# First version of a fused graph-attention layer and top-2 mixture-of-experts layer, written as five hand-synchronised engine programs with routing through DRAM

A Trainium2 kernel in raw Bass, reviewed for correctness before it was run.

## The reference

~~~python
import numpy as np
import jax
import jax.numpy as jnp
def _softmax(x, axis=-1):
    return jax.nn.softmax(x, axis=axis)
def _gelu(x):
    return jax.nn.gelu(x, approximate=True)
def _silu(x):
    return jax.nn.silu(x)
def _sigmoid(x):
    return jax.nn.sigmoid(x)
def _layernorm(x, axis=-1, eps=1e-05):
    m = jnp.mean(x, axis=axis, keepdims=True)
    v = jnp.var(x, axis=axis, keepdims=True)
    return (x - m) / jnp.sqrt(v + eps)
def _scatter_add(tgt, idx, src, axis=0):
    return tgt.at[idx].add(src)
def _segment_sum(src, seg, n):
    return jax.ops.segment_sum(src, seg, n)
kernel_name = 'mk_adj_ffn_d1_adj_r2_3ca6a2'
def setup_inputs(seed: int=0):
    np.random.seed(seed)
    _w = jnp.asarray
    def _rec_inputs():
        import jax
        import jax.numpy as jnp
        _gk = jax.random.key(seed)
        x = -0.0002928 + 1 * jax.random.normal(jax.random.fold_in(_gk, 1), (128, 128, 128), jnp.float32)
        _a = jax.random.bernoulli(jax.random.fold_in(_gk, 2), 0.125, (128, 128))
        adj = _a.astype(jnp.int32)
        return (x, adj)
    x, adj = _rec_inputs()
    def _L0_gnn_setup():
        import jax, jax.numpy as jnp
        import numpy as np
        LEAKY_ALPHA = 0.2
        key = jax.random.key(seed)
        k1, k2, k3, k4 = jax.random.split(key, 4)
        B, N, Fin, Fout = (8, 1024, 128, 128)
        h = jax.random.normal(k1, (B, N, Fin), dtype=jnp.float32)
        adj = jax.random.randint(k2, (N, N), 0, 2, dtype=jnp.int32)
        W = jax.random.normal(k3, (Fin, Fout), dtype=jnp.float32) * (1.414 * (6.0 / (Fin + Fout)) ** 0.5)
        a = jax.random.normal(k4, (2 * Fout, 1), dtype=jnp.float32) * (1.414 * (6.0 / (2 * Fout + 1)) ** 0.5)
        return {'h': h, 'adj': adj, 'W': W, 'a': a}
    _L0_gnn_all = _L0_gnn_setup()
    _L0_gnn_in = {k: v for k, v in _L0_gnn_all.items() if k in ('W', 'a')}
    del _L0_gnn_all
    def _L0_ffn_setup():
        import jax, jax.numpy as jnp
        import numpy as np
        TOP_K = 2
        LN_EPS = 1e-05
        key = jax.random.key(seed)
        ks = jax.random.split(key, 8)
        B, S, D, E, H = (16, 512, 128, 8, 512)
        x = jax.random.normal(ks[0], (B, S, D), dtype=jnp.float32)
        Wr = jax.random.normal(ks[1], (D, E), dtype=jnp.float32) * 0.1
        br = jnp.zeros((E,), dtype=jnp.float32)
        ln_g = jnp.ones((E, D), dtype=jnp.float32)
        ln_b = jnp.zeros((E, D), dtype=jnp.float32)
        W1 = jax.random.normal(ks[2], (E, D, H), dtype=jnp.float32) * (1.0 / np.sqrt(D))
        b1 = jnp.zeros((E, H), dtype=jnp.float32)
        W2 = jax.random.normal(ks[3], (E, H, D), dtype=jnp.float32) * (1.0 / np.sqrt(H))
        b2 = jnp.zeros((E, D), dtype=jnp.float32)
        return {'x': x, 'Wr': Wr, 'br': br, 'ln_g': ln_g, 'ln_b': ln_b, 'W1': W1, 'b1': b1, 'W2': W2, 'b2': b2}
    _L0_ffn_all = _L0_ffn_setup()
    _L0_ffn_in = {k: v for k, v in _L0_ffn_all.items() if k in ('Wr', 'br', 'ln_g', 'ln_b', 'W1', 'b1', 'W2', 'b2')}
    del _L0_ffn_all
    return {'x': x, 'adj': adj, 'L0_gnn_W': _L0_gnn_in['W'], 'L0_gnn_a': _L0_gnn_in['a'], 'L0_ffn_Wr': _L0_ffn_in['Wr'], 'L0_ffn_br': _L0_ffn_in['br'], 'L0_ffn_ln_g': _L0_ffn_in['ln_g'], 'L0_ffn_ln_b': _L0_ffn_in['ln_b'], 'L0_ffn_W1': _L0_ffn_in['W1'], 'L0_ffn_b1': _L0_ffn_in['b1'], 'L0_ffn_W2': _L0_ffn_in['W2'], 'L0_ffn_b2': _L0_ffn_in['b2']}
def reference(x, adj, L0_gnn_W, L0_gnn_a, L0_ffn_Wr, L0_ffn_br, L0_ffn_ln_g, L0_ffn_ln_b, L0_ffn_W1, L0_ffn_b1, L0_ffn_W2, L0_ffn_b2):
    import jax
    import jax.numpy as jnp
    def _L0_gnn_ref(h, adj, W, a):
        import jax, jax.numpy as jnp
        import numpy as np
        LEAKY_ALPHA = 0.2
        Fout = W.shape[1]
        Wh = jnp.einsum('bnf,fo->bno', h, W)
        a1 = a[:Fout, 0]
        a2 = a[Fout:, 0]
        s_i = Wh @ a1
        s_j = Wh @ a2
        e = jax.nn.leaky_relu(s_i[:, :, None] + s_j[:, None, :], negative_slope=LEAKY_ALPHA)
        N = Wh.shape[1]
        mask = (adj > 0) | jnp.eye(N, dtype=bool)
        e = jnp.where(mask[None, :, :], e, -jnp.inf)
        attention = jax.nn.softmax(e, axis=-1)
        attention = jnp.nan_to_num(attention, nan=0.0)
        h_prime = jnp.einsum('bij,bjo->bio', attention, Wh)
        return jax.nn.elu(h_prime)
    def _L0_ffn_ref(x, Wr, br, ln_g, ln_b, W1, b1, W2, b2):
        import jax, jax.numpy as jnp
        import numpy as np
        TOP_K = 2
        LN_EPS = 1e-05
        B, S, D = x.shape
        N = B * S
        xt = x.reshape(N, D)
        logits = xt @ Wr + br
        probs = jax.nn.softmax(logits, axis=-1)
        top_p, top_idx = jax.lax.top_k(probs, TOP_K)
        weights = top_p / top_p.sum(axis=-1, keepdims=True)
        mu = xt.mean(axis=-1, keepdims=True)
        var = ((xt - mu) ** 2).mean(axis=-1, keepdims=True)
        xn = (xt - mu) * jax.lax.rsqrt(var + LN_EPS)
        xe = xn[None, :, :] * ln_g[:, None, :] + ln_b[:, None, :]
        h = jax.nn.gelu(jnp.einsum('end,edh->enh', xe, W1) + b1[:, None, :], approximate=False)
        y = jnp.einsum('enh,ehd->end', h, W2) + b2[:, None, :]
        y_tok = jnp.transpose(y, (1, 0, 2))
        sel = jnp.take_along_axis(y_tok, top_idx[:, :, None], axis=1)
        out = (weights[:, :, None] * sel).sum(axis=1)
        return out.reshape(B, S, D)
    x = x + _L0_gnn_ref(_layernorm(x, axis=-1), adj, L0_gnn_W, L0_gnn_a)
    x = x + _L0_ffn_ref(_layernorm(x, axis=-1), L0_ffn_Wr, L0_ffn_br, L0_ffn_ln_g, L0_ffn_ln_b, L0_ffn_W1, L0_ffn_b1, L0_ffn_W2, L0_ffn_b2)
    return x
_drawn_inputs = setup_inputs
def setup_inputs(seed=0):
    import zlib
    import numpy as np
    out = dict(_drawn_inputs(seed))
    spreads = {'L0_ffn_br': (0.0, 0.1),
     'L0_ffn_ln_g': (1.0, 0.2),
     'L0_ffn_ln_b': (0.0, 0.286),
     'L0_ffn_b1': (0.0, 0.288),
     'L0_ffn_b2': (0.0, 0.1)}
    factors = {}
    for name, (base, spread) in spreads.items():
        noise = np.random.default_rng([zlib.crc32(name.encode()), seed]).standard_normal(out[name].shape)
        drawn = base * np.exp(spread * noise) if base else spread * noise
        out[name] = jnp.asarray(drawn.astype(out[name].dtype))
    for name, factor in factors.items():
        out[name] = (out[name] * factor).astype(out[name].dtype)
    return out
~~~

## The kernel

A first version; none has passed the check yet.

The kernel computes a graph-attention residual and then a top-2 expert FFN residual, keeping all of x in SBUF. Phase A pipelines 32 groups of four batches through normalisation, attention, residual and routing. It scatters each token's fp16 high/low row, with its pair id and weight, into per-expert regions of DRAM. Phase B walks 136 tiles of 256 rows, picks each tile's expert weights by a register, and scatters the weighted results to `y_d`. A last pass adds the two expert outputs per token into `x1` and stores it.

~~~python
import concourse.bass as bass
from concourse import mybir
from contextlib import ExitStack
F32 = mybir.dt.float32
F16 = mybir.dt.float16
BF16 = mybir.dt.bfloat16
I32 = mybir.dt.int32
ALU = mybir.AluOpType
ACT = mybir.ActivationFunctionType
AXX = mybir.AxisListType.X
B, N, D = 128, 128, 128
E, H = 8, 512
HC = H // 128
GB = 4
NG = B // GB
CB = 8
BLK = 4 * GB
PAIRS = 2 * B * N
TP = 256
NT = PAIRS // TP + E
CAP = B * N + TP
ROW = D + 2
EPS = 1e-5
ROUTE = 19
SLOPE = 0.2
NEG = -1e30
WS = 64.0
def program(nc, x, adj, W, a, Wr, br, ln_g, ln_b, W1, b1, W2, b2, out):
    ctx = ExitStack()
    with ctx:
        def sb(name, shape, dt=F32):
            return ctx.enter_context(nc.sbuf_tensor(name, shape, dt))
        def sem(name):
            return ctx.enter_context(nc.semaphore(name))
        rows_d = nc.dram_tensor("rows_d", [E * CAP + TP, ROW], I32).ap()
        y_d = nc.dram_tensor("y_d", [PAIRS, D], F32).ap()
        ps = ctx.enter_context(nc.psum_tensor("ps", [128, 8, 512], F32))
        def bank(n):
            return ps[:, n, :].rearrange("p (b d) -> p b d", b=GB)
        ps_hT, ps_wh, ps_s, ps_pT, ps_att, ps_xT = (bank(n) for n in range(6))
        ps_l = ps[:, 6, 0:GB * E].rearrange("p (b e) -> p b e", e=E)
        ps_r = ps[:, 7, 0:BLK * E].rearrange("p (b e) -> p b e", e=E)
        ident = sb("ident", [128, 128])
        ident16 = sb("ident16", [128, 128], F16)
        ones_b = sb("ones_b", [128, 128], BF16)
        tri_b = sb("tri_b", [128, 128], BF16)
        ones2 = sb("ones2", [2, 128], F16)
        minus_half = sb("minus_half", [128, 2 * GB])
        rev = sb("rev", [128, E])
        ecap = sb("ecap", [128, E])
        ids = sb("ids", [128, B, 2], I32)
        pad = sb("pad", [128, ROW], I32)
        tile_no = sb("tile_no", [1, NT])
        iota_i = sb("iota_i", [128, 2 * E + NT], I32)
        zero8 = sb("zero8", [1, E])
        adj_i = sb("adj_i", [128, 128], I32)
        mask_bias = sb("mask_bias", [128, 128])
        w_gnn = sb("w_gnn", [128, 128])
        w_gnnT = sb("w_gnnT", [128, 128])
        small_rows = sb("small_rows", [64, 128])
        cols = sb("cols", [128, 64])
        wa = sb("wa", [128, 2])
        wa1_rep = sb("wa1_rep", [128, 128])
        wa2_rep = sb("wa2_rep", [128, 128])
        wr = sb("wr", [128, E])
        br_row = sb("br_row", [1, E])
        br_rep = sb("br_rep", [128, E])
        ones_row = sb("ones_row", [1, 128])
        g_ws = sb("g_ws", [128, E])
        w_stage = sb("w_stage", [128, 2, H])
        w1h = sb("w1h", [128, E * H], F16)
        w1l = sb("w1l", [128, E * H], F16)
        w2h = sb("w2h", [128, E * H], F16)
        w2l = sb("w2l", [128, E * H], F16)
        b1c = sb("b1c", [128, E * HC])
        b2_f = sb("b2_f", [1, E * D])
        b2_h = sb("b2_h", [1, E * D], F16)
        b2_l = sb("b2_l", [1, E * D], F16)
        b2_hl = sb("b2_hl", [2, E * D], F16)
        x1 = sb("x1", [128, B, D])
        xhl = sb("xhl", [128, 4, GB, 2 * D], F16)
        st1 = sb("st1", [128, 2, GB, 6])
        mv1 = sb("mv1", [128, 2, GB, 2])
        veps1 = sb("veps1", [128, 2, GB])
        rstd1 = sb("rstd1", [128, 2, GB])
        h = sb("h", [128, 2, GB, D])
        hT = sb("hT", [128, 2, GB, 128])
        wh = sb("wh", [128, 2, GB, D])
        e_sc = sb("e_sc", [128, 2, GB, 128])
        p = sb("p", [128, 2, GB, 128])
        nmx = sb("nmx", [128, 2, GB])
        sm = sb("sm", [128, 2, GB])
        rsm = sb("rsm", [128, 2, GB])
        pT = sb("pT", [128, 2, GB, 128])
        hp = sb("hp", [128, 2, GB, D])
        mn = sb("mn", [128, 2, GB, D])
        st2 = sb("st2", [128, 2, GB, 6])
        mv2 = sb("mv2", [128, 2, GB, 2])
        vq = sb("vq", [128, 2, 2 * GB])
        rec2 = sb("rec2", [128, 2, GB])
        rq = sb("rq", [128, 2, 2 * GB])
        rtot = sb("rtot", [128, 2, GB])
        unsc = sb("unsc", [128, 2, GB])
        xn = sb("xn", [128, 2, GB, D])
        xnT = sb("xnT", [128, 2, GB, 128])
        lg = sb("lg", [128, BLK, E])
        lg2 = sb("lg2", [128, BLK, E])
        eq = sb("eq", [128, BLK, E])
        top1 = sb("top1", [128, BLK])
        top2 = sb("top2", [128, BLK])
        pick = sb("pick", [128, 2, BLK])
        oh1 = sb("oh1", [128, BLK, E])
        oh2 = sb("oh2", [128, BLK, E])
        both = sb("both", [128, BLK, E], BF16)
        blk_sum = sb("blk_sum", [128, E])
        seen = sb("seen", [128, E])
        seen_b = sb("seen_b", [128, E], BF16)
        gap = sb("gap", [128, BLK])
        egap = sb("egap", [128, BLK])
        den = sb("den", [128, BLK])
        rk = sb("rk", [128, BLK, E])
        pos = sb("pos", [128, 2, BLK])
        meta = sb("meta", [128, 2, BLK, 2], I32)
        row_out = sb("row_out", [128, 2, 2, GB, ROW], I32)
        idx = sb("idx", [128, 2, 2 * GB], I32)
        til_i = sb("til_i", [1, E], I32)
        til = sb("til", [1, E])
        t0 = sb("t0", [1, E + 1])
        jump = sb("jump", [1, E])
        past = sb("past", [1, NT])
        rf = sb("rf", [1, NT])
        ef = sb("ef", [1, NT])
        tabs = sb("tabs", [1, 2 * NT + E], I32)
        row_in = sb("row_in", [128, 4, 2, ROW], I32)
        rT = sb("rT", [128, 2, 2 * TP], F16)
        hid = sb("hid", [128, 2, HC, TP])
        hid_h = sb("hid_h", [128, 2, HC, TP], F16)
        hid_l = sb("hid_l", [128, 2, HC, TP], F16)
        yw = sb("yw", [128, 2, 2, D])
        def sems(names):
            return {n: sem("s_" + n) for n in names.split()}
        S = sems("""const w_rows cols_T cols wT_T wT wa_mm wa reps prep w_staged w_hi w_lo b1_mm b1c b2_parts b2_moved
            x_in stats1 aggr1 veps1 rstd1 h hT_ps hT wh_ps wh s_ps e leaky nmx p pT_ps pT att_ps rsm hp mn ex
            elu x1 stats2 aggr2 vq_chain vq rq scales xn xn_hi xn_lo xT_ps xT l_ps l route gap egap both seen
            rank_ps idx rows1 rows2 cnt_ps tab_chain tab pads
            rT_ps rT up_ps gelu hid_hi hid_lo down_ps yw c_half c_sum stored""")
        s_scat = [sem(f"s_scat{n}") for n in range(2)]
        s_rows_in = [sem(f"s_rows_in{n}") for n in range(4)]
        s_y_out = [sem(f"s_y_out{n}") for n in range(2)]
        s_y_in = [sem(f"s_y_in{n}") for n in range(2)]
        def done(ins, name):
            ins.then_inc(S[name], 1)
        def wait(eng, s, v):
            if not (isinstance(v, int) and v <= 0):
                eng.wait_ge(S[s] if isinstance(s, str) else s, v)
        class Chain:
            def __init__(self, eng, name, base, steps):
                self.eng, self.name, self.base, self.left, self.n = eng, name, base, steps, 0
            def __call__(self, ins):
                self.n += 1
                ins.then_inc(S[self.name], 1)
                self.eng.wait_ge(S[self.name], self.base + self.n)
            def end(self):
                assert self.n == self.left, self.n
        def group(g):
            return not isinstance(g, int) or 0 <= g < NG
        def of(g, b=None):
            return bass.ds(g * GB, GB) if b is None else bass.ds(g * GB + b, 1)
        def x1_of(g, b):
            return x1[:, of(g, b), :].rearrange("p a d -> p (a d)")
        LOOP_A = 9
        TURNS_A = (NG - 3 - LOOP_A) // 4
        def phase_a(eng, slot):
            for s in range(-3, LOOP_A):
                slot(s, s % 4, (s - 5) // 4)
            with eng.Fori(0, TURNS_A) as i:
                for k in range(4):
                    slot(i * 4 + (LOOP_A + k), (LOOP_A + k) % 4, i + (LOOP_A - 5) // 4)
            for s in range(LOOP_A + 4 * TURNS_A, NG + 5):
                slot(s, s % 4, (s - 5) // 4)
        def routes(s, k):
            return k == 1 and not (isinstance(s, int) and s < 5)
        TURNS_B = (NT - 2 - 2) // 4
        def phase_b(eng, slot):
            for s in range(-2, 2):
                slot(s, s % 4)
            with eng.Fori(0, TURNS_B) as i:
                for k in range(4):
                    slot(i * 4 + (2 + k), (2 + k) % 4)
            for s in range(2 + 4 * TURNS_B, NT):
                slot(s, s % 4)
        def tile(t):
            return not isinstance(t, int) or 0 <= t < NT
        def ps_rT(q):
            return ps[:, q, 0:TP].bitcast(F16)
        def ps_up(q):
            return ps[:, 2 + 2 * q:4 + 2 * q, :].rearrange("p b (c t) -> p (b c) t", t=TP)
        def ps_y(q):
            return ps[:, 6 + q, 0:TP].rearrange("p (s d) -> p s d", s=2)
        def y_in(q):
            return (w1h, w1l)[q][:, :].bitcast(F32).rearrange("p (b d) -> p b d", b=CB)
        block = ctx.enter_context(nc.Block())
        @block.sync
        def _(sp):
            xv = x.rearrange("b n d -> n b d")
            def load_x(i):
                wait(sp, "x_in", i * 16)
                v = bass.ds(i * CB, CB)
                sp.dma_start(x1[:, v, :], xv[:, v, :]).then_inc(S["x_in"], 16)
            load_x(0)
            load_x(1)
            for dst, src in [(adj_i[:, :], adj), (w_gnn[:, :], W), (wr[:, :], Wr),
                             (br_row[:, :], br.rearrange("(o e) -> o e", o=1)),
                             (small_rows[0:32, :], b1.rearrange("e (c p) -> (e c) p", p=128)),
                             (small_rows[32:40, :], ln_g), (small_rows[40:48, :], ln_b),
                             (small_rows[48:50, :], a.rearrange("(r p) o -> r (p o)", r=2)),
                             (b2_f[:, :], b2.rearrange("(o e) d -> o (e d)", o=1))]:
                sp.dma_start(dst, src).then_inc(S["w_rows"], 16)
            for n in range(2 * E):
                wait(sp, "w_staged", 16 * n)
                wait(sp, "w_lo", n - 1)
                wait(sp, "b1_mm", n // 2 if n % 2 == 0 else 0)
                if n % 2 == 0:
                    src, dst = W1[n // 2], w_stage[:, 0, :]
                else:
                    src = W2[n // 2].rearrange("(c p) d -> p c d", p=128)
                    dst = w_stage[:, 1, :].rearrange("p (c d) -> p c d", c=HC)
                sp.dma_start(dst, src).then_inc(S["w_staged"], 16)
                if n in (5, 9):
                    load_x(2 if n == 5 else 3)
            wait(sp, "b2_parts", 2)
            sp.dma_start(b2_hl[0:1, :], b2_h[:, :]).then_inc(S["b2_moved"], 16)
            sp.dma_start(b2_hl[1:2, :], b2_l[:, :]).then_inc(S["b2_moved"], 16)
            with sp.Fori(4, B // CB) as i:
                load_x(i)
            wait(sp, "tab", 1)
            for q in range(2):
                wait(sp, s_scat[q], 128 * (NG // 2))
            no_pair = pad[:, :].rearrange("p (c r) -> p c r", c=1).to_broadcast([128, TP // 128, ROW])
            for e in range(E):
                n_e = sp.value_load(tabs[0:1, 2 * NT + e:2 * NT + e + 1], min_val=0, max_val=B * N)
                sp.dma_start(rows_d[bass.ds(n_e + e * CAP, TP), :].rearrange("(c p) r -> p c r", p=128),
                             no_pair).then_inc(S["pads"], 16)
            sp.dma_start(rows_d[E * CAP:E * CAP + TP, :].rearrange("(c p) r -> p c r", p=128),
                         no_pair).then_inc(S["pads"], 16)
            wait(sp, "pads", 16 * (E + 1))
            def load_rows(t, k):
                r = sp.value_load(tabs[0:1, bass.ds(t, 1)], min_val=0, max_val=E * CAP)
                sp.dma_start(row_in[:, k, :, :], rows_d[bass.ds(r, TP), :].rearrange("(c p) r -> p c r", p=128))\
                    .then_inc(s_rows_in[k], 16)
            for k in range(4):
                load_rows(k, k)
            with sp.Fori(1, NT // 4) as i:
                for k in range(4):
                    wait(sp, "rT_ps", i * 4 + (k - 3))
                    wait(sp, "yw", i * 4 + (k - 3))
                    wait(sp, s_y_out[k % 2], i * 64 + (16 * (k - k % 2) - 32))
                    load_rows(i * 4 + k, k)
            for q in range(2):
                wait(sp, s_y_out[q], 16 * NT)
            yv = y_d.rearrange("(b n k) d -> n b (k d)", n=N, k=2)
            ov = out.rearrange("b n d -> n b d")
            def load_y(c, q):
                sp.dma_start(y_in(q), yv[:, bass.ds(c * CB, CB), :]).then_inc(s_y_in[q], 16)
            def store(c):
                wait(sp, "c_sum", c + 1)
                v = bass.ds(c * CB, CB)
                sp.dma_start(ov[:, v, :], x1[:, v, :]).then_inc(S["stored"], 16)
            for q in range(2):
                load_y(q, q)
            with sp.Fori(0, B // CB // 2 - 1) as i:
                for q in range(2):
                    store(i * 2 + q)
                    load_y(i * 2 + (2 + q), q)
            for q in range(2):
                store(B // CB - 2 + q)
            wait(sp, "stored", 16 * (B // CB))
        @block.gpsimd
        def _(pool):
            for t, v in ((ident, 0.0), (tri_b, 1.0), (ones_b, 1.0), (ones2, 1.0), (ones_row, 1.0),
                         (minus_half, -0.5), (seen, 0.0), (zero8, 0.0)):
                done(pool.memset(t[:, :], v), "const")
            done(pool.memset(pad[:, 0:D], 0), "const")
            done(pool.memset(pad[:, D:D + 1], PAIRS), "const")
            done(pool.memset(pad[:, D + 1:ROW], 0), "const")
            done(pool.iota(ids[:, :, :], pattern=[[2 * N, B], [1, 2]], base=0, channel_multiplier=2), "const")
            done(pool.iota(iota_i[:, 0:E], pattern=[[-1, E]], base=E, channel_multiplier=0), "const")
            done(pool.iota(iota_i[:, E:2 * E], pattern=[[CAP, E]], base=0, channel_multiplier=0), "const")
            done(pool.iota(iota_i[:, 2 * E:], pattern=[[1, NT]], base=0, channel_multiplier=0), "const")
            wait(pool, "const", 15)
            done(pool.affine_select(out=ident[:, :], in_=ident[:, :], compare_op=ALU.not_equal, fill=1.0, base=0,
                                    pattern=[[-1, 128]], channel_multiplier=1), "const")
            done(pool.affine_select(out=tri_b[:, :], in_=tri_b[:, :], compare_op=ALU.is_gt, fill=0.0, base=0,
                                    pattern=[[1, 128]], channel_multiplier=-1), "const")
            def slot(s, k, j):
                g, q = s + 3, (k + 3) % 2
                if group(g):
                    wait(pool, "const", 17)
                    wait(pool, "veps1", g + 1)
                    done(pool.tensor_tensor(rstd1[:, q, :], veps1[:, q, :], minus_half[:, 0:GB], ALU.pow), "rstd1")
                g, q = s, k % 2
                if group(g):
                    wait(pool, "vq", g + 1)
                    done(pool.tensor_tensor(rq[:, q, :], vq[:, q, :], minus_half[:, :], ALU.pow), "rq")
                g, q = s - 5, (k - 5) % 2
                if group(g):
                    wait(pool, "rows1", g + 1)
                    wait(pool, "rows2", g + 1)
                    pool.nop(nofuse=True)
                    for n in range(2 * GB):
                        pool.indirect_dma_start(
                            rows_d[:, :], bass.IndirectOffsetOnAxis(ap=idx[:, q, n:n + 1], axis=0),
                            row_out[:, q, n // GB, n % GB, :], None).then_inc(s_scat[q], 16)
            phase_a(pool, slot)
            def slot_b(s, k):
                if tile(s) and not (isinstance(s, int) and s < 0):
                    wait(pool, "yw", s + 1)
                    pool.nop(nofuse=True)
                    for c in range(2):
                        pool.indirect_dma_start(
                            y_d[:, :],
                            bass.IndirectOffsetOnAxis(ap=row_in[:, k, c, D:D + 1], axis=0),
                            yw[:, k % 2, c, :], None, bounds_check=PAIRS - 1,
                            oob_is_err=False).then_inc(s_y_out[k % 2], 16)
            phase_b(pool, slot_b)
        @block.scalar
        def _(act):
            def slot(s, k, j):
                if isinstance(s, int) and s + 3 < E:
                    e = s + 3
                    wait(act, "cols", 2)
                    wait(act, "w_staged", 16 * (2 * e + 1))
                    done(act.activation(w1h[:, e * H:(e + 1) * H], w_stage[:, 0, :], ACT.Copy,
                                        scale=g_ws[:, e:e + 1]), "w_hi")
                    wait(act, "w_staged", 16 * (2 * e + 2))
                    done(act.activation(w2h[:, e * H:(e + 1) * H], w_stage[:, 1, :], ACT.Copy, scale=WS), "w_hi")
                g, q = s + 1, (k + 1) % 2
                if group(g):
                    wait(act, "nmx", g + 1)
                    for b in range(GB):
                        last = act.activation(p[:, q, b, :], p[:, q, b, :], ACT.Exp, bias=nmx[:, q, b:b + 1],
                                              accum_out=sm[:, q, b:b + 1])
                    done(last, "p")
                g, q = s, k % 2
                if group(g):
                    wait(act, "mn", g + 1)
                    done(act.activation(mn[:, q, :, :], mn[:, q, :, :], ACT.Exp), "ex")
                g, q = s + 2, k % 2
                if group(g):
                    wait(act, "hT_ps", g + 1)
                    wait(act, "s_ps", g - 1)
                    done(act.copy(hT[:, q, :, :], ps_hT), "hT")
                g, q = s + 1, (k + 1) % 2
                if group(g):
                    wait(act, "pT_ps", g + 1)
                    wait(act, "att_ps", g - 1)
                    done(act.copy(pT[:, q, :, :], ps_pT), "pT")
                g, q = s + 2, k % 2
                if group(g):
                    wait(act, "wh_ps", g + 1)
                    wait(act, "att_ps", g - 1)
                    done(act.copy(wh[:, q, :, :], ps_wh), "wh")
                if routes(s, k):
                    wait(act, "gap", j + 1)
                    done(act.activation(egap[:, :], gap[:, :], ACT.Exp), "egap")
                g, q = s - 5, (k - 5) % 2
                if group(g):
                    wait(act, s_scat[q], (g - q) * 64)
                    wait(act, "rows1", g + 1)
                    done(act.copy(row_out[:, q, 1, :, 0:D].bitcast(F16), row_out[:, q, 0, :, 0:D].bitcast(F16)), "rows2")
                g, q = s - 1, (k - 1) % 2
                if group(g):
                    wait(act, "xT_ps", g + 1)
                    wait(act, "l_ps", g - 1)
                    done(act.copy(xnT[:, q, :, :], ps_xT), "xT")
            phase_a(act, slot)
            wait(act, "tab", 1)
            def slot_b(s, k):
                t, q = s + 2, k % 2
                if tile(t):
                    wait(act, "rT_ps", t + 1)
                    wait(act, "up_ps", t - 1)
                    done(act.copy(rT[:, q, :], ps_rT(q)), "rT")
                t, q = s + 1, (k + 1) % 2
                if tile(t):
                    e = act.value_load(tabs[0:1, bass.ds(t + NT, 1)], min_val=0, max_val=E - 1)
                    wait(act, "up_ps", t + 1)
                    wait(act, "hid_lo", t - 1)
                    for c in range(HC):
                        last = act.activation(hid[:, q, c, :], ps_up(q)[:, c, :], ACT.Gelu,
                                              bias=b1c[:, bass.ds(e * HC + c, 1)], scale=1.0 / WS)
                    done(last, "gelu")
                t, q = s, k % 2
                if tile(t):
                    wait(act, "down_ps", t + 1)
                    wait(act, s_y_out[q], (t - q) * 16)
                    for c in range(2):
                        last = act.activation(yw[:, q, c, :], ps_y(q)[:, c, :], ACT.Copy,
                                              scale=row_in[:, k, c, D + 1:ROW].bitcast(F32))
                    done(last, "yw")
            phase_b(act, slot_b)
        @block.vector
        def _(dve):
            def spread(ap, shape, dim):
                return ap.unsqueeze(dim).to_broadcast(shape)
            wait(dve, "const", 17)
            dve.tensor_copy(ident16[:, :], ident[:, :])
            dve.tensor_copy(rev[:, :], iota_i[:, 0:E])
            dve.tensor_copy(ecap[:, :], iota_i[:, E:2 * E])
            done(dve.tensor_copy(tile_no[:, :], iota_i[0:1, 2 * E:]), "prep")
            wait(dve, "w_rows", 16 * 9)
            prep = Chain(dve, "prep", 1, 3)
            prep(dve.tensor_scalar(mask_bias[:, :], adj_i[:, :], 0.0, None, ALU.is_gt))
            prep(dve.tensor_tensor(mask_bias[:, :], mask_bias[:, :], ident[:, :], ALU.max))
            prep(dve.tensor_scalar(mask_bias[:, :], mask_bias[:, :], 1.0, -NEG, ALU.subtract, ALU.mult))
            prep.end()
            done(dve.tensor_scalar(b2_h[:, :], b2_f[:, :], WS, None, ALU.mult), "b2_parts")
            wait(dve, "b2_parts", 1)
            done(dve.scalar_tensor_tensor(b2_l[:, :], b2_f[:, :], WS, b2_h[:, :], ALU.mult, ALU.subtract), "b2_parts")
            wait(dve, "cols_T", 1)
            done(dve.tensor_copy(cols[:, 0:50], ps[:, 0, 0:50]), "cols")
            wait(dve, "cols", 1)
            done(dve.tensor_scalar(g_ws[:, :], cols[:, 32:40], WS, None, ALU.mult), "cols")
            wait(dve, "wT_T", 1)
            done(dve.tensor_copy(w_gnnT[:, :], ps[:, 1, 0:128]), "wT")
            wait(dve, "wa_mm", 1)
            dve.tensor_copy(br_rep[:, :], ps[:, 2, 2:2 + E])
            done(dve.tensor_copy(wa[:, :], ps[:, 2, 0:2]), "wa")
            wait(dve, "wa", 1)
            dve.tensor_copy(wa1_rep[:, :], wa[:, 0:1].to_broadcast([128, 128]))
            done(dve.tensor_copy(wa2_rep[:, :], wa[:, 1:2].to_broadcast([128, 128])), "reps")
            def norm_stats(g, q, st, mv, stats, aggr):
                dve.nop(nofuse=True)
                for b in range(GB):
                    last = dve.bn_stats(st[:, q, b, :], x1_of(g, b))
                done(last, stats)
                wait(dve, stats, g + 1)
                dve.nop(nofuse=True)
                for b in range(GB):
                    last = dve.bn_aggr(mv[:, q, b, :], st[:, q, b, :])
                done(last, aggr)
                wait(dve, aggr, g + 1)
            def scores(g, q):
                wait(dve, "s_ps", g + 1)
                done(dve.tensor_tensor(e_sc[:, q, :, :], ps_s, spread(mask_bias[:, :], [128, GB, 128], 1), ALU.add), "e")
                wait(dve, "e", g + 1)
                wait(dve, "pT_ps", g - 1)
                done(dve.scalar_tensor_tensor(p[:, q, :, :], e_sc[:, q, :, :], SLOPE, e_sc[:, q, :, :],
                                              ALU.mult, ALU.max), "leaky")
                wait(dve, "leaky", g + 1)
                done(dve.tensor_reduce(nmx[:, q, :], p[:, q, :, :], AXX, ALU.max, negate=True), "nmx")
            def attended(g, q):
                wait(dve, "p", g + 1)
                done(dve.reciprocal(rsm[:, q, :], sm[:, q, :]), "rsm")
                wait(dve, "rsm", g + 1)
                wait(dve, "att_ps", g + 1)
                done(dve.tensor_tensor(hp[:, q, :, :], ps_att, spread(rsm[:, q, :], [128, GB, D], 2), ALU.mult), "hp")
                wait(dve, "hp", g + 1)
                done(dve.tensor_scalar(mn[:, q, :, :], hp[:, q, :, :], 0.0, None, ALU.min), "mn")
            def first_norm(g, q):
                wait(dve, "rstd1", g + 1)
                wait(dve, "hT_ps", g - 1)
                for b in range(GB):
                    last = dve.tensor_scalar(h[:, q, b, :], x1_of(g, b), mv1[:, q, b, 0:1], rstd1[:, q, b:b + 1],
                                             ALU.subtract, ALU.mult)
                done(last, "h")
            def first_stats(g, q, k):
                wait(dve, "x_in", (g - k % 2) * 8 + 16)
                norm_stats(g, q, st1, mv1, "stats1", "aggr1")
                done(dve.tensor_scalar(veps1[:, q, :], mv1[:, q, :, 1], EPS, None, ALU.add), "veps1")
            def residual(g, q):
                wait(dve, "ex", g + 1)
                done(dve.scalar_tensor_tensor(hp[:, q, :, :], hp[:, q, :, :], 0.0, mn[:, q, :, :], ALU.max, ALU.add), "elu")
                wait(dve, "elu", g + 1)
                done(dve.scalar_tensor_tensor(x1[:, of(g), :], hp[:, q, :, :], -1.0, x1[:, of(g), :], ALU.add, ALU.add), "x1")
                wait(dve, "x1", g + 1)
                norm_stats(g, q, st2, mv2, "stats2", "aggr2")
                c = Chain(dve, "vq_chain", g * 3, 3)
                c(dve.tensor_scalar(vq[:, q, 0:GB], mv2[:, q, :, 1], EPS, None, ALU.add))
                c(dve.reciprocal(rec2[:, q, :], vq[:, q, 0:GB]))
                c(dve.tensor_tensor(vq[:, q, GB:], rec2[:, q, :], mv2[:, q, :, 1], ALU.mult))
                c.end()
                done(dve.tensor_scalar(vq[:, q, GB:], vq[:, q, GB:], EPS, None, ALU.add), "vq")
            def logits(g, q, k):
                wait(dve, "l_ps", g + 1)
                done(dve.tensor_tensor(lg[:, k * GB:(k + 1) * GB, :], ps_l, spread(unsc[:, q, :], [128, GB, E], 2),
                                       ALU.mult), "l")
            def tokens(g, q, k):
                wait(dve, "rq", g + 1)
                dve.tensor_tensor(unsc[:, q, :], vq[:, q, GB:], rq[:, q, GB:], ALU.mult)
                done(dve.tensor_tensor(rtot[:, q, :], rq[:, q, 0:GB], rq[:, q, GB:], ALU.mult), "scales")
                wait(dve, "scales", g + 1)
                wait(dve, "xT_ps", g - 1)
                for b in range(GB):
                    last = dve.tensor_scalar(xn[:, q, b, :], x1_of(g, b), mv2[:, q, b, 0:1], rtot[:, q, b:b + 1],
                                             ALU.subtract, ALU.mult)
                done(last, "xn")
                wait(dve, "xn", g + 1)
                done(dve.tensor_copy(xhl[:, k, :, 0:D], xn[:, q, :, :]), "xn_hi")
                wait(dve, "xn_hi", g + 1)
                done(dve.tensor_tensor(xhl[:, k, :, D:2 * D], xn[:, q, :, :], xhl[:, k, :, 0:D], ALU.subtract), "xn_lo")
            ALLE = [128, BLK, E]
            def picks(j, c):
                wait(dve, "l", j * 4 + 4)
                c(dve.tensor_tensor(lg[:, :, :], lg[:, :, :], spread(br_rep[:, :], ALLE, 1), ALU.add))
                for src, top, oh, n in ((lg, top1, oh1, 0), (lg2, top2, oh2, 1)):
                    c(dve.tensor_reduce(top[:, :], src[:, :, :], AXX, ALU.max))
                    c(dve.tensor_tensor(eq[:, :, :], src[:, :, :], spread(top[:, :], ALLE, 2), ALU.is_equal))
                    c(dve.tensor_tensor(eq[:, :, :], eq[:, :, :], spread(rev[:, :], ALLE, 1), ALU.mult))
                    c(dve.tensor_reduce(pick[:, n, :], eq[:, :, :], AXX, ALU.max))
                    c(dve.tensor_tensor(oh[:, :, :], spread(pick[:, n, :], ALLE, 2), spread(rev[:, :], ALLE, 1),
                                        ALU.is_equal))
                    if n == 0:
                        c(dve.scalar_tensor_tensor(lg2[:, :, :], oh1[:, :, :], -3e38, lg[:, :, :], ALU.mult, ALU.add))
                        done(dve.tensor_copy(seen_b[:, :], seen[:, :]), "seen")
                done(dve.tensor_tensor(both[:, :, :], oh1[:, :, :], oh2[:, :, :], ALU.add), "both")
                done(dve.tensor_tensor(gap[:, :], top2[:, :], top1[:, :], ALU.subtract), "gap")
            def places(j, c, k, ids_of):
                wait(dve, "both", j + 1)
                c(dve.tensor_reduce(blk_sum[:, :], both[:, :, :].rearrange("p b e -> p e b"), AXX, ALU.add))
                dve.tensor_tensor(seen[:, :], seen[:, :], blk_sum[:, :], ALU.add)
                wait(dve, "egap", j + 1)
                c(dve.tensor_scalar(den[:, :], egap[:, :], 1.0, None, ALU.add))
                c(dve.reciprocal(den[:, :], den[:, :]))
                c(dve.tensor_scalar(meta[:, 0, :, 1].bitcast(F32), den[:, :], 1.0 / WS, None, ALU.mult))
                dve.tensor_tensor(meta[:, 1, :, 1].bitcast(F32), meta[:, 0, :, 1].bitcast(F32), egap[:, :], ALU.mult)
                for n in range(2):
                    dve.tensor_copy(meta[:, n, :, 0], ids[:, ids_of, n])
                wait(dve, "rank_ps", j + 1)
                c(dve.tensor_tensor(rk[:, :, :], ps_r, spread(ecap[:, :], ALLE, 1), ALU.add))
                dve.tensor_tensor(eq[:, :, :], rk[:, :, :], oh1[:, :, :], ALU.mult)
                c(dve.tensor_tensor(lg2[:, :, :], rk[:, :, :], oh2[:, :, :], ALU.mult))
                dve.tensor_reduce(pos[:, 0, :], eq[:, :, :], AXX, ALU.add)
                c(dve.tensor_reduce(pos[:, 1, :], lg2[:, :, :], AXX, ALU.add))
            def rows(g, q, k):
                wait(dve, s_scat[q], (g - q) * 64)
                wait(dve, "xn_lo", g + 1)
                dve.tensor_copy(row_out[:, q, 0, :, 0:D].bitcast(F16), xhl[:, k, :, :])
                for n in range(2):
                    dve.tensor_copy(row_out[:, q, n, :, D:ROW], meta[:, n, k * GB:(k + 1) * GB, :])
                done(dve.tensor_copy(idx[:, q, :].rearrange("p (n b) -> p n b", n=2),
                                     pos[:, :, k * GB:(k + 1) * GB]), "rows1")
            def slot(s, k, j):
                if isinstance(s, int) and s + 3 < E:
                    e = s + 3
                    v = slice(e * H, (e + 1) * H)
                    wait(dve, "w_hi", 2 * e + 1)
                    done(dve.scalar_tensor_tensor(w1l[:, v], w_stage[:, 0, :], g_ws[:, e:e + 1], w1h[:, v],
                                                  ALU.mult, ALU.subtract), "w_lo")
                    wait(dve, "w_hi", 2 * e + 2)
                    done(dve.scalar_tensor_tensor(w2l[:, v], w_stage[:, 1, :], WS, w2h[:, v],
                                                  ALU.mult, ALU.subtract), "w_lo")
                    if e == E - 1:
                        wait(dve, "b1_mm", E)
                        done(dve.tensor_tensor(b1c[:, :], ps[:, 7, 0:E * HC], cols[:, 0:E * HC], ALU.add), "b1c")
                if group(s + 1):
                    scores(s + 1, (k + 1) % 2)
                if group(s):
                    attended(s, k % 2)
                if group(s + 2):
                    first_norm(s + 2, k % 2)
                if group(s - 2):
                    logits(s - 2, k % 2, (k - 2) % 4)
                if routes(s, k):
                    c = Chain(dve, "route", j * ROUTE, ROUTE)
                    picks(j, c)
                if group(s + 3):
                    first_stats(s + 3, (k + 3) % 2, (k + 3) % 4)
                if group(s):
                    residual(s, k % 2)
                if routes(s, k):
                    places(j, c, k, bass.ds(j * BLK, BLK))
                    c.end()
                if group(s - 5):
                    rows(s - 5, (k - 5) % 2, (k - 5) % 4)
                if group(s - 1):
                    tokens(s - 1, (k - 1) % 2, (k - 1) % 4)
            phase_a(dve, slot)
            c = Chain(dve, "tab_chain", 0, 34)
            c(dve.tensor_copy(seen_b[:, :], seen[:, :]))
            wait(dve, "cnt_ps", 1)
            dve.memset(t0[:, 0:1], 0.0)
            dve.tensor_copy(tabs[:, 2 * NT:], ps[0:1, 7, 0:E])
            c(dve.tensor_scalar(til_i[:, :], ps[0:1, 7, 0:E], TP - 1.0, None, ALU.add))
            c(dve.tensor_scalar(til_i[:, :], til_i[:, :], TP.bit_length() - 1, None, ALU.logical_shift_right))
            c(dve.tensor_copy(til[:, :], til_i[:, :]))
            c(dve.tensor_tensor_scan(t0[:, 1:], til[:, :], zero8[:, :], 0.0, ALU.add, ALU.add))
            c(dve.tensor_scalar(jump[:, :], til[:, :], -float(TP), float(CAP), ALU.mult, ALU.add))
            c(dve.memset(ef[:, :], 0.0))
            c(dve.tensor_scalar(rf[:, :], tile_no[:, :], float(TP), None, ALU.mult))
            for e in range(1, E):
                c(dve.tensor_scalar(past[:, :], tile_no[:, :], t0[:, e:e + 1], None, ALU.is_ge))
                c(dve.tensor_tensor(ef[:, :], ef[:, :], past[:, :], ALU.add))
                c(dve.scalar_tensor_tensor(rf[:, :], past[:, :], jump[:, e - 1:e], rf[:, :], ALU.mult, ALU.add))
            c(dve.tensor_scalar(past[:, :], tile_no[:, :], t0[:, E:E + 1], None, ALU.is_lt))
            c(dve.scalar_tensor_tensor(rf[:, :], rf[:, :], -float(E * CAP), past[:, :], ALU.add, ALU.mult))
            c(dve.tensor_scalar(tabs[:, 0:NT], rf[:, :], float(E * CAP), None, ALU.add))
            c(dve.tensor_copy(tabs[:, NT:2 * NT], ef[:, :]))
            c(dve.memset(past[:, :], 0.0))
            c.end()
            done(dve.memset(past[:, :], 0.0), "tab")
            def slot_b(s, k):
                t, q = s + 1, (k + 1) % 2
                if tile(t):
                    wait(dve, "gelu", t + 1)
                    wait(dve, "down_ps", t - 1)
                    done(dve.tensor_copy(hid_h[:, q, :, :], hid[:, q, :, :]), "hid_hi")
                    wait(dve, "hid_hi", t + 1)
                    done(dve.tensor_tensor(hid_l[:, q, :, :], hid[:, q, :, :], hid_h[:, q, :, :], ALU.subtract), "hid_lo")
            phase_b(dve, slot_b)
            with dve.Fori(0, B // CB // 2) as i:
                for q in range(2):
                    v = bass.ds(i * 2 * CB + q * CB, CB)
                    wait(dve, s_y_in[q], i * 16 + 16)
                    done(dve.tensor_tensor(x1[:, v, :], x1[:, v, :], y_in(q)[:, :, 0:D], ALU.add), "c_half")
                    wait(dve, "c_half", i * 2 + (q + 1))
                    done(dve.tensor_tensor(x1[:, v, :], x1[:, v, :], y_in(q)[:, :, D:2 * D], ALU.add), "c_sum")
        @block.tensor
        def _(pe):
            wait(pe, "const", 17)
            wait(pe, "w_rows", 16 * 9)
            done(pe.transpose(ps[:, 0, 0:50], small_rows[0:50, :], ident[0:50, 0:50]), "cols_T")
            done(pe.transpose(ps[:, 1, 0:128], w_gnn[:, :], ident[:, :]), "wT_T")
            wait(pe, "cols", 1)
            wait(pe, "wT", 1)
            pe.matmul(ps[:, 2, 0:2], w_gnnT[:, :], cols[:, 48:50], start=True, stop=True)
            done(pe.matmul(ps[:, 2, 2:2 + E], ones_row[:, :], br_row[:, :], start=True, stop=True), "wa_mm")
            wait(pe, "reps", 1)
            def transposes(dst, src, q):
                for b in range(GB):
                    last = pe.transpose(dst[:, b, :], src[:, q, b, :], ident[:, :])
                return last
            def slot(s, k, j):
                if isinstance(s, int) and s + 3 < E:
                    e = s + 3
                    wait(pe, "w_staged", 16 * (2 * e + 1))
                    for c in range(HC):
                        last = pe.matmul(ps[:, 7, e * HC + c:e * HC + c + 1], w_stage[:, 0, c * 128:(c + 1) * 128],
                                         cols[:, 40 + e:41 + e], start=True, stop=True)
                    done(last, "b1_mm")
                g, q = s + 2, k % 2
                if group(g):
                    wait(pe, "h", g + 1)
                    wait(pe, "hT", g)
                    done(transposes(ps_hT, h, q), "hT_ps")
                g, q = s + 1, (k + 1) % 2
                if group(g):
                    wait(pe, "p", g + 1)
                    wait(pe, "pT", g)
                    done(transposes(ps_pT, p, q), "pT_ps")
                g, q = s + 2, k % 2
                if group(g):
                    wait(pe, "hT", g + 1)
                    wait(pe, "wh", g)
                    for b in range(GB):
                        last = pe.matmul(ps_wh[:, b, :], hT[:, q, b, :], w_gnn[:, :], start=True, stop=True)
                    done(last, "wh_ps")
                    wait(pe, "e", g)
                    for b in range(GB):
                        pe.matmul(ps_s[:, b, :], wa2_rep[:, :], hT[:, q, b, :], start=True, stop=False)
                        last = pe.matmul(ps_s[:, b, :], hT[:, q, b, :], wa1_rep[:, :], start=False, stop=True)
                    done(last, "s_ps")
                g, q = s + 1, (k + 1) % 2
                if group(g):
                    wait(pe, "pT", g + 1)
                    wait(pe, "wh", g + 1)
                    wait(pe, "hp", g)
                    for b in range(GB):
                        last = pe.matmul(ps_att[:, b, :], pT[:, q, b, :], wh[:, q, b, :], start=True, stop=True)
                    done(last, "att_ps")
                if routes(s, k):
                    wait(pe, "seen", j + 1)
                    wait(pe, "both", j + 1)
                    wait(pe, "b1c", 1)
                    if not (isinstance(j, int) and j == 0):
                        wait(pe, "route", j * ROUTE)
                    pe.matmul(ps_r, ones_b[:, :], seen_b[:, :].unsqueeze(1).to_broadcast([128, BLK, E]),
                              start=True, stop=False)
                    for b in range(BLK - 1):
                        pe.matmul(ps_r[:, b + 1:BLK, :], ones_b[:, :],
                                  both[:, b:b + 1, :].to_broadcast([128, BLK - 1 - b, E]),
                                  start=False, stop=False)
                    last = pe.matmul(ps_r, tri_b[:, :], both[:, :, :], start=False, stop=True)
                    done(last, "rank_ps")
                g, q = s - 1, (k - 1) % 2
                if group(g):
                    wait(pe, "xn", g + 1)
                    wait(pe, "xT", g)
                    done(transposes(ps_xT, xn, q), "xT_ps")
                    wait(pe, "xT", g + 1)
                    wait(pe, "l", g)
                    for b in range(GB):
                        last = pe.matmul(ps_l[:, b, :], xnT[:, q, b, :], wr[:, :], start=True, stop=True)
                    done(last, "l_ps")
            phase_a(pe, slot)
            wait(pe, "tab_chain", 1)
            done(pe.matmul(ps[:, 7, 0:E], ones_b[:, :], seen_b[:, :], start=True, stop=True), "cnt_ps")
            wait(pe, "b2_moved", 32)
            wait(pe, "tab", 1)
            def slot_b(s, k):
                t, q, k4 = s + 2, k % 2, (k + 2) % 4
                if tile(t):
                    wait(pe, s_rows_in[k4], (t - k4) * 4 + 16)
                    wait(pe, "rT", t - 1)
                    for part in range(2):
                        for c in range(2):
                            n = part * 2 + c
                            last = pe.transpose(ps_rT(q)[:, n * 128:(n + 1) * 128],
                                                row_in[:, k4, c, part * (D // 2):(part + 1) * (D // 2)].bitcast(F16), ident16[:, :])
                    done(last, "rT_ps")
                t, q = s + 1, (k + 1) % 2
                if tile(t):
                    e = pe.value_load(tabs[0:1, bass.ds(t + NT, 1)], min_val=0, max_val=E - 1)
                    wait(pe, "rT", t + 1)
                    wait(pe, "gelu", t - 1)
                    for c in range(HC):
                        v = bass.ds(e * H + c * 128, 128)
                        pe.matmul(ps_up(q)[:, c, :], w1h[:, v], rT[:, q, 0:TP], start=True, stop=False)
                        pe.matmul(ps_up(q)[:, c, :], w1h[:, v], rT[:, q, TP:], start=False, stop=False)
                        last = pe.matmul(ps_up(q)[:, c, :], w1l[:, v], rT[:, q, 0:TP], start=False, stop=True)
                    done(last, "up_ps")
                t, q = s, k % 2
                if tile(t):
                    e = pe.value_load(tabs[0:1, bass.ds(t + NT, 1)], min_val=0, max_val=E - 1)
                    wait(pe, "hid_lo", t + 1)
                    wait(pe, "yw", t - 1)
                    for c2 in range(2):
                        y, u = ps_y(q)[:, c2, :], slice(c2 * 128, (c2 + 1) * 128)
                        pe.matmul(y, ones2[:, :], b2_hl[:, bass.ds(e * D, D)], start=True, stop=False)
                        for c in range(HC):
                            v = bass.ds(e * H + c * D, D)
                            pe.matmul(y, hid_h[:, q, c, u], w2h[:, v], start=False, stop=False)
                            pe.matmul(y, hid_h[:, q, c, u], w2l[:, v], start=False, stop=False)
                            last = pe.matmul(y, hid_l[:, q, c, u], w2h[:, v], start=False, stop=c == HC - 1)
                    done(last, "down_ps")
            phase_b(pe, slot_b)
_INS = ['x', 'adj', 'L0_gnn_W', 'L0_gnn_a', 'L0_ffn_Wr', 'L0_ffn_br', 'L0_ffn_ln_g', 'L0_ffn_ln_b', 'L0_ffn_W1',
        'L0_ffn_b1', 'L0_ffn_W2', 'L0_ffn_b2']
_OUTS = [((B, N, D), 'float32')]
def kernel(**inputs):
    import numpy as _np
    import concourse.bacc as _bacc
    from concourse import mybir as _mybir
    from concourse.bass_utils import run_bass_kernel_spmd as _run
    nc = _bacc.Bacc("TRN2", target_bir_lowering=False, num_devices=1)
    arrays, args = {}, []
    for name in _INS:
        v = _np.ascontiguousarray(inputs[name])
        arrays[f"in_{name}_dram"] = v
        args.append(nc.dram_tensor(f"in_{name}_dram", v.shape, _mybir.dt.from_np(v.dtype), kind="ExternalInput").ap())
    for i, (shape, dtype) in enumerate(_OUTS):
        dt = _mybir.dt.from_np(_np.dtype(dtype))
        args.append(nc.dram_tensor(f"out_{i}_dram", shape, dt, kind="ExternalOutput").ap())
    program(nc, *args)
    r = _run(nc, [arrays], core_ids=[0])
    got = tuple(r.results[0][f"out_{i}_dram"] for i in range(len(_OUTS)))
    return got[0]
~~~

## The check

The check is the build for the chip, then a run in the instruction-level simulator with its race detector on. The run must end, and the outputs must be finite and agree with the reference within bounds. The ways it can end:

A. it passes
B. a data race: two accesses to the same memory (SBUF, PSUM or DRAM) that nothing orders, a PSUM bank conflict among them
C. a semaphore race: a wait that different increments can meet, or an increment or clear that is not ordered with a wait and can change what the wait sees
D. deadlock or hang: instructions wait on each other for ever, whether the build finds the cycle, the simulator stops, or the run times out
E. NaN or inf turns up in an output or on the way
F. wrong values: finite, but they differ from the reference by more than the check allows
G. a read of memory that was never written or still holds another tile's data, or an access out of bounds
H. the build refuses the kernel: no space, an operand or instruction that the hardware rules do not allow, or a check of the builder such as low-precision accumulation
I. the chip stops the program with an error

## The review, before the run

**SBUF space.** Rounding each tensor to 32 bytes, the allocations come to about 211,900 bytes per partition. The largest are `x1` 65,536, the four weight tensors 32,768, ten 4 KiB group buffers, the b2 tensors 10,240, `row_out` 8,320 and the `hid` family 16,384. The Trainium skill's SBUF page gives 224 KiB less 16 KiB of descriptor scratch, which is 212,992. It fits with about 1 KiB to spare, so a reserve larger by more than that would make the build refuse it.

**Slots.** `TURNS_A` is 5, so slots run -3..8, 9..28 and 29..36. Every group index inside the loop lies in 0..31. Routing fires at s = 5, 9, …, 33, giving j = 0..7. `TURNS_B` is 33, so tiles 0..135 are each visited once.

**Chains.** `picks` has 12 steps and `places` 7, matching `ROUTE` = 19. The table chain counts 34, `prep` 3 and `vq_chain` 3. `const` reaches 15 before the selects and 17 after them.

**Phase A PSUM.** Each bank has one producer and one reader.
- Bank 0 waits `hT` ≥ g, bank 1 `wh`, bank 2 `e`, bank 3 `pT`, bank 4 `hp`, bank 5 `xT` and bank 6 `l`.
- Bank 7 passes from the b1 products to ranks through `b1c` and `route`, then to counts through `tab_chain`.
- Several `start=True` matmuls share a bank, but each group closes before the next opens. Clearing written-bits keeps the data.

**Double buffers.** `p` waits `pT_ps` ≥ g-1, `hT` waits `s_ps` ≥ g-1, `wh` and `pT` wait `att_ps` ≥ g-1, and `xnT` waits `l_ps` ≥ g-1. `xhl` has four slots; `rows(s - 5)` precedes `tokens(s - 1)` in the slot that reuses one. `row_out` and `idx` wait `s_scat[q]` ≥ (g-q)*64, which is 128 per earlier group of that parity.

**Staged weights.** DMA n waits for n-1 `w_lo` increments, and W1 loads also wait `b1_mm`. The x chunks issued at n = 5 and 9 arrive in time for slots 1 and 3. No cycle appears.

**Phase B.** Reload of `row_in[k]` waits `rT_ps` and `yw` ≥ t-3. It also waits `s_y_out` ≥ 64i+16(k-q)-32, exactly the count after tile t-4. Tile t-2 of that parity cannot scatter before that count, because `yw` waits `(t - q) * 16`. Partial DMA increments therefore cannot stand in for one another. The final 16*NT = 2176 equals 68 tiles at 32. `ps_rT`, `ps_up` and `ps_y` use disjoint banks per parity, guarded by `rT`, `gelu` and `yw`.

**DRAM.** Pad rows follow the scatters, and loads wait `pads` = 144. Rounded-up tiles read fewer than 256 rows past `n_e`, all padded. Surplus tiles read the block at `E*CAP`. Pad id 32768 exceeds `PAIRS - 1`, so it is skipped. `y_in` overwrites `w1h`/`w1l` only after both scatter totals.

**Same-engine reads.** Dependent vector operations are separated by a chain or a later completed increment. `unsc`, `seen` and `eq` have no increment of their own, but a following one is waited on.

**Values.** The score matmuls give s_j along the free axis and s_i along partitions. The mask stays finite. `rtot` and `unsc` reproduce the two nested normalisations. The factor 64 cancels in the Gelu scale and in `meta`. Counts fit bf16 and positions fit fp32. A weight copied as int32 loses at most about 2^-17 if it is converted through fp32. A near tie in the router could still flip one expert.

**Least trust.** The SBUF margin comes first. Next are operand forms the builder may dislike, such as the register-indexed `bias=b1c[...]`, and whether the detector resolves the concurrent scatters by actual row.

A 0.58, B 0.09, C 0.03, D 0.04, E 0.01, F 0.09, G 0.03, H 0.12, I 0.01

Forecast: A

## The result

The version passed the check.

## Why

The build took the kernel, the run ended, and no race or value error was reported. That result covers the whole kernel; no run leaves a guard out, so each line's part is read from the code, and every slip below is not run.

**SBUF space.** With 32-byte rounding the allocations come to 211,904 bytes per partition against about 208 KiB usable, about 1 KiB spare. One more 4 KiB group buffer would not have fitted by that count.

**Start-up order.** SP loads weights and x in one program. `load_x(2 if n == 5 else 3)` places x chunks between weight loads. In slot 1 the vector engine's `first_stats` for group 4 waits for `x_in` 48. Had chunk 2 come after the weight loop, SP would stop at n = 12 on `wait(sp, "w_lo", n - 1)`, needing 11. Only 10 exist by slot 1, and the eleventh comes from the vector engine in slot 2. Each would wait for the other.

**Loop-carried counts.** The route block fires at s = 5, 9, …, 33, so j is 0..7, and j = i + 1 inside the loop. `picks` has 12 chain steps and `places` 7, which `c.end()` checks against `ROUTE`. With a smaller `ROUTE` the assertion would stop the trace.

**Bank 7.** It holds the b1 products, then the ranks, then the counts. `wait(pe, "b1c", 1)`, `wait(pe, "route", j * ROUTE)` and `wait(pe, "tab_chain", 1)` order each new writer behind the previous reader. The second repeats what `wait(pe, "both", j + 1)` already implies: the vector engine waits for its chained read of the ranks to finish before it issues the next block's `both`.

**Row buffers in phase B.** Tile t's load into `row_in[:, k]` waits for `rT_ps` and `yw` at t-3 and for `s_y_out` at `i * 64 + (16 * (k - k % 2) - 32)`, the full total of that parity through tile t-4. Tile t-2 cannot add to it early, because its `yw` first waits `(t - q) * 16`, the same total. One semaphore for both parities would let another tile's partial increments meet the wait.

**Padding.** Experts need at most floor((32768 + 8·255)/256) = 135 tiles, so at least one of the 136 holds only pad rows. Its ids are `PAIRS`, above `bounds_check=PAIRS - 1`, so every row is skipped. SP still waits for 16·136 per parity, two scatters of 16 for each of 68 tiles. The run ended, so in the simulator a fully skipped scatter still gives its 16.

**Exact routing.** `seen_b` is bf16. A partition sees one token per batch and the two picks differ, so a count is at most 128, within bf16's exact integers up to 256. Rows stay below 133,376, exact in fp32. More than 256 batches could make ranks collide.

**Numerics.** The mask uses a finite -1e30 and the diagonal is always kept, so no softmax row is empty. Weights are scaled by `WS`, which `meta` and the Gelu scale undo, and the expert matmul operands are split into fp16 high and low parts.

The evidence does not settle how large the output error was, how close any router tie came, or whether the int32 copy of the weight bits is exact. If it passes through fp32, the error is about 2^-17 at most.

## On a chip

The scheme needs a scatter whose rows are all out of bounds to post its full 16 increments, and nothing shown confirms that on silicon. The Vector engine page says integer operands are converted to fp32 and are exact only below 2^24, so the weight bits copied as int32 may be rounded on a chip. Nothing shown gives a chip run.

## The review in hindsight

The forecast was right. The deciding step was counting `s_y_out` against the `row_in` reload and then showing that tile t-2 cannot scatter before that count, which removes the partial-increment hazard. The slot arithmetic and the bank 7 hand-over also hold. The SBUF sum holds, and so does its conclusion that the kernel fits.

One gap is real. The review says a pad id "is skipped" and that "The final 16*NT = 2176 equals 68 tiles at 32", but it never joins the two. The total is reached only if a scatter that skips every row still posts its increments. At least one such tile always exists, since experts fill at most 135 of 136. That was an open hang risk inside the D share, and only the run closes it for the simulator.

"Counts fit bf16" was stated without its bound of 128. "No cycle appears" for the staged weights gave the arrival slots but not the case that would deadlock.

## What to carry to other kernels

Where a wait would count only some of the DMA increments in flight, give each slot or parity its own semaphore, and check that a later transfer cannot start before the awaited total is reached; the DMA page says partial increments do not show which data has landed. When padding makes a transfer skip all its rows, ask whether the completion count still arrives. When one queue feeds two consumers' data, find the last load that fits before the consumer's progress becomes the queue's own wait. Bound every count kept in a narrow dtype with the real maximum.
